# A change to a kernel

A Trainium2 kernel in raw Bass for eight cores. Each change is traced through the code before it is run; then its result is given, and at the end why.

## The inputs

From the reference program:

~~~python
kernel_name = 'mk_adj_resnorm_d1_adj_r2_5cf552'
_drawn_inputs = setup_inputs
def setup_inputs(seed: int=0):
    np.random.seed(seed)
    _w = jnp.asarray
    def _rec_inputs():
        import jax
        import jax.numpy as jnp
        _gk = jax.random.key(seed)
        x = 7.22e-05 + 1 * jax.random.normal(jax.random.fold_in(_gk, 1), (8, 1024, 512), jnp.float32)
        _a = jax.random.bernoulli(jax.random.fold_in(_gk, 2), 0.00390625, (1024, 1024))
        _a = jnp.logical_or(_a, jnp.eye(1024, dtype=bool))
        _af = _a.astype(jnp.float32)
        adj = _af
        return (x, adj)
    x, adj = _rec_inputs()
    def _L0_gnn_setup():
        import jax, jax.numpy as jnp
        import numpy as np
        EPS = 1e-08
        def _row_stochastic_causal(A, causal_mask):
            A = A * causal_mask
            deg = jnp.maximum(A.sum(axis=-1, keepdims=True), EPS)
            return A / deg
        key = jax.random.key(seed)
        k = jax.random.split(key, 5)
        B, N, D = (4, 1024, 512)
        s = 1.0 / np.sqrt(D)
        h = jax.random.normal(k[0], (B, N, D), dtype=jnp.float32)
        W_lang = jax.random.normal(k[1], (D, D), dtype=jnp.float32) * s
        W_grav = jax.random.normal(k[2], (D, D), dtype=jnp.float32) * s
        W_V = jax.random.normal(k[3], (D, D), dtype=jnp.float32) * s
        W_O = jax.random.normal(k[4], (D, D), dtype=jnp.float32) * s
        causal_mask = jnp.tril(jnp.ones((N, N), dtype=jnp.float32))
        gate_logit = jnp.zeros((), jnp.float32)
        log_sigma = jnp.zeros((), jnp.float32)
        return {'h': h, 'causal_mask': causal_mask, 'W_lang': W_lang, 'W_grav': W_grav, 'W_V': W_V, 'W_O': W_O, 'gate_logit': gate_logit, 'log_sigma': log_sigma}
    _L0_gnn_all = _L0_gnn_setup()
    _L0_gnn_in = {k: v for k, v in _L0_gnn_all.items() if k in ('W_lang', 'W_grav', 'W_V', 'W_O', 'gate_logit', 'log_sigma')}
    del _L0_gnn_all
    return {'x': x, 'adj': adj, 'L0_gnn_W_lang': _L0_gnn_in['W_lang'], 'L0_gnn_W_grav': _L0_gnn_in['W_grav'], 'L0_gnn_W_V': _L0_gnn_in['W_V'], 'L0_gnn_W_O': _L0_gnn_in['W_O'], 'L0_gnn_gate_logit': _L0_gnn_in['gate_logit'], 'L0_gnn_log_sigma': _L0_gnn_in['log_sigma']}
def setup_inputs(seed=0):
    import zlib
    import numpy as np
    out = dict(_drawn_inputs(seed))
    spreads = {}
    factors = {}
    for name, (base, spread) in spreads.items():
        noise = np.random.default_rng([zlib.crc32(name.encode()), seed]).standard_normal(out[name].shape)
        drawn = base * np.exp(spread * noise) if base else spread * noise
        out[name] = jnp.asarray(drawn.astype(out[name].dtype))
    for name, factor in factors.items():
        out[name] = (out[name] * factor).astype(out[name].dtype)
    return out
~~~

## The kernel

This version passes the check below. Parts that the changes do not touch are left out, as marked.

~~~python
from contextlib import ExitStack
import concourse.bass as bass
from concourse import mybir
P = 128
F32 = mybir.dt.float32
F16 = mybir.dt.float16
U32 = mybir.dt.uint32
ALU = mybir.AluOpType
ACT = mybir.ActivationFunctionType
AX_X = mybir.AxisListType.X
CORES = 8
EPS = 1e-8
# ... lines 13 to 16 left out
BANK = 512
BANKS = 8
DMA = 16
WARM_UP = 12
HI, LO = 0, 1
L, G = 0, 1
WL, WG, WV, WO, WVO = range(5)
def program(nc, x, xT, adj, WlT, Wg_blocks, Wv, WoT, gate_logit, log_sigma, y):
    N, D = x.shape
    NT = N // P
    DC = D // P
    HALVES = N // BANK
    UPPER = NT * (NT - 1) // 2
    DIAG = 2 * UPPER
    row_base = [sum(NT - 1 - r for r in range(i)) for i in range(NT)]
    HALF = NT // 2
    halves = [slice(h * BANK, (h + 1) * BANK) for h in range(HALVES)]
# ... lines 34 to 37 left out
    pieces_of = [[p for p, piece in enumerate(w_pieces) if piece[0] == n] for n in range(5)]
    setup_jobs = [("raw", (L, c, 0)) for c in range(DC)] + [("z", (L, c, 1)) for c in range(DC)]
    setup_jobs += [("z", (G, c, h)) for h in (1, 0) for c in range(DC)] + [("wvo", i) for i in range(DC)]
    SETUP = len(setup_jobs)
# ... lines 42 to 44 left out
    def zs_to(n):
        return min(n + 1, ZS)
    SETUP_BANKS = 7
    TOP_BANK = 7
    top_after = {11: "vo"}
    w_top_after = {8: (WV,), 9: (WO,)}
    scale_after = {11: ("vo", WV, WO + 1)}
    hi_after = {3: pieces_of[WG], 11: pieces_of[WV], 12: pieces_of[WO]}
    tops = {name: n + 1 for n, name in enumerate(("l", "x", "g", "vo", "wvo"))}
# ... lines 54 to 68 stand in the diff
    normalise_in_row = [()] * 5 + [(0,), (1,), (2,)]
    out_banks = [4, 5] * (NT // 2)
    def rest(in_row):
        return range(in_row[LAST][-1] + 1, NT)
    with ExitStack() as ctx:
        def sb(name, shape, dt=F32):
            return ctx.enter_context(nc.sbuf_tensor(name, shape, dt))
        def signal(name):
            return ctx.enter_context(nc.semaphore(name))
        banks = ctx.enter_context(nc.psum_tensor("banks", [P, BANKS, BANK], F32))
# ... lines 79 to 88 stand in the diff
        wvo = sb("wvo", [P, 2, DC, D], F16)
        ident = sb("ident", [P, P])
        xT32 = sb("xT32", [P, HALVES, DC, BANK])
        xs = sb("xs", [P, 2, DC, N], F16)
        z = [sb("zl", [P, 2, DC, N], F16), sb("zg", [P, 2, DC, N], F16)]
        vo = sb("vo", [P, 2, NT, D], F16)
        low_l = sb("low_l", [P, HALF * NT + HALF * HALF, P])
        low_g_late = sb("low_g_late", [P, HALF * HALF, P])
        acc = [sb("acc_l", [P, LAST, P]), sb("acc_g", [P, LAST, P])]
        rn_b = sb("rn_b", [P, N])
        nsq_b = sb("nsq_b", [P, N])
# ... lines 100 to 106 stand in the diff
        wscale = sb("wscale", [P, 5])
        wtmp = sb("wtmp", [P, 6])
        xpart = sb("xpart", [P, len(x_pieces)])
        xmax = sb("xmax", [P, 1])
        xtop = sb("xtop", [P, 1])
        sx = sb("sx", [P, 1])
        xtmp = sb("xtmp", [P, 1])
        fraw = sb("fraw", [P, 1])
        gate = sb("gate", [P, 1])
# ... lines 116 to 128 left out
        ones = sb("ones", [P, 1])
        coef = sb("coef", [P, NT, 2])
        stats = sb("stats", [P, NT, 2, 6])
        mv = sb("mv", [P, NT, 2])
        lnp = sb("lnp", [P, NT, 3])
        x_loaded = [signal(f"x_piece{n}_loaded") for n in range(len(x_pieces))]
        wl_loaded = [signal(f"wl{c}_loaded") for c in range(DC)]
        w_loaded = {n: [signal(f"w{n}_half{h}_loaded") for h in range(2)] for n in (WG, WV, WO)}
# ... lines 137 to 148 stand in the diff
        x_hi = [signal(f"x_half{h}_hi") for h in range(HALVES)]
        w_hi = signal("w_hi")
        scalars_exp = signal("scalars_exp")
        proj_hi = signal("proj_hi")
# ... lines 153 to 159 stand in the diff
        scale_ready = signal("scale_ready")
        w_lo = signal("w_lo")
        proj_drained = signal("proj_drained")
        gram_drained = [signal("gram_l_drained"), signal("gram_g_drained")]
        spread_read = signal("spread_read")
        sq_ready = signal("sq_ready")
        nsq_ready = signal("nsq_ready")
        rn_ready = signal("rn_ready")
        low_g_ready = signal("low_g_ready")
        row_g_ready = signal("row_g_ready")
        coef_ready = signal("coef_ready")
# ... lines 171 to 177 stand in the diff
        vec_link = signal("vec_link")
        ident_zero = signal("ident_zero")
        ident_ready = signal("ident_ready")
        halves_ready = signal("halves_ready")
        wl_scaled = signal("wl_scaled")
        wl_lo = signal("wl_lo")
        x_scaled = signal("x_scaled")
        x_lo = [signal(f"x_half{h}_lo") for h in range(HALVES)]
# ... lines 186 to 196 left out
        rows = flat(xs, "p h c n -> p (h c n)").bitcast(F32).rearrange("p (t d) -> p t d", t=NT)
# ... lines 198 to 204 left out
        def low_columns(k, i):
            runs = [(slice(0, min(i + 1, HALF)), low_blocks[k][0][:, i:min(i, HALF - 1) * NT + i + 1:NT, :])]
            if i >= HALF:
                runs.append((slice(HALF, i + 1),
                             low_blocks[k][1][:, i - HALF:(i - HALF) * HALF + i - HALF + 1:HALF, :]))
            return runs
        def low_diagonal(k):
            return [(slice(0, HALF), low_blocks[k][0][:, 0:(HALF - 1) * (NT + 1) + 1:NT + 1, :]),
                    (slice(HALF, NT), low_blocks[k][1][:, 0:HALF * HALF:HALF + 1, :])]
        def mask_up(i):
            return mask[:, row_base[i]:row_base[i] + LAST - i, :]
        def mask_low(i):
            return mask[:, UPPER + row_base[i]:UPPER + row_base[i] + LAST - i, :]
        def tiles(row):
            return row.rearrange("p (t q) -> p t q", q=P)
# ... lines 220 to 226 stand in the diff
        w32 += [flat(vo, "p h t d -> p (h t d)").bitcast(F32)[:, 0:DC * D].rearrange("p (c e) -> p c e", c=DC),
                flat(low_g_late, "p s q -> p (s q)").rearrange("p (c e) -> p c e", c=DC)]
        def in_parts(t):
            return t.rearrange("p (h c e) -> p h c e", h=2, c=DC)
        wv_s = in_parts(low_l_flat.bitcast(F16)[:, 0:2 * DC * D])
        wo_s = in_parts(flat(vo, "p h t d -> p (h t d)")[:, 2 * DC * D:4 * DC * D])
        w_split = [wl, wg, wv_s, wo_s, wvo]
        kt = [flat(w, "p h c e -> p (h c e)").rearrange("p (s h t q) -> p s h t q", s=2, h=2, t=NT)[:, s]
              for w in (wl, wg) for s in range(2)]
        assert len(kt) == KT_SLOTS
        def kt_part(i, part, columns):
            return kt[i % KT_SLOTS][:, part, columns, :]
        last_in_bank = [max(n for n in range(SETUP) if n % SETUP_BANKS == b) for b in range(SETUP_BANKS)]
        def setup_bank(n):
            return banks[:, n % SETUP_BANKS, :]
        def z_part(k, part, c, h):
            return z[k][:, part, c, halves[h]]
        def top_ps(column):
            return banks[:, TOP_BANK, column * P:(column + 1) * P]
        y_rows = y.rearrange("(t p) d -> t p d", p=P)
        halves_of_d = [slice(0, D // 2), slice(D // 2, D)]
        last_out = [banks[:, out_banks[LAST], :], banks[:, 0, :]]
        block = ctx.enter_context(nc.Block())
        @block.sync
        def _(sp):
            for c in range(DC):
                sp.dma_start(w32[WL][:, c, :], WlT[c * P:(c + 1) * P, :]).then_inc(wl_loaded[c], DMA)
            sp.wait_ge(x_loaded[-2], DMA)
            for n, src in ((WG, Wg_blocks.rearrange("c p d e -> p c (d e)")),
                           (WV, Wv.rearrange("(c p) e -> p c e", p=P)), (WO, WoT.rearrange("(c p) e -> p c e", p=P))):
                for h in range(2):
                    chunks = slice(h * DC // 2, (h + 1) * DC // 2)
                    sp.dma_start(w32[n][:, chunks, :], src[:, chunks, :]).then_inc(w_loaded[n][h], DMA)
# ... lines 260 to 270 stand in the diff
            sp.wait_ge(y_stored, DMA * (NT + 1))
        @block.tensor
        def _(pe):
            def three_passes(out, left, right, done, x_half=None, w_part=None, right_part=None, between=None):
                passes = [(c, a, b) for a, b in ((HI, HI), (HI, LO), (LO, HI)) for c in range(DC)]
                if x_half is not None:
                    passes = [(c, a, b) for c in range(DC) for a, b in ((HI, HI), (LO, HI), (HI, LO))]
                for n, (c, a, b) in enumerate(passes):
                    if x_half is not None and a == HI:
                        pe.wait_ge((x_hi, x_lo)[b][x_half], c + 1)
                    if w_part is not None and (a, b) == (HI, HI) and c == 0:
                        pe.wait_ge(w_hi, w_part + 1)
                    if w_part is not None and (a, b) == (LO, HI) and c == 0:
# ... lines 284 to 286 left out
                    if between is not None:
                        between(n, len(passes))
                    last = nc.tensor.matmul(out, left(a, c), right(b, c), start=(n == 0), stop=(n == len(passes) - 1))
# ... lines 290 to 296 left out
            def v_job(t, between=None):
                if t < 2:
                    bank_free(last_in_bank[4 + t])
                else:
                    pe.wait_ge(proj_drained, ZS + t - 1)
                three_passes(proj[t % 2], lambda a, d: xs[:, a, d, t * P:(t + 1) * P],
                             lambda a, d: wvo[:, a, d, :], proj_ready, right_part=pieces_of[WVO][0] if t == 0 else None,
                             between=between)
            def spread(n, column, ready):
                pe.wait_ge(ready, 1)
                if n > 0:
                    pe.wait_ge(spread_read, HALVES * n)
                for h in range(HALVES):
                    for t in range(BANK // P):
                        col = column[:, h * BANK // P + t:h * BANK // P + t + 1]
                        last = nc.tensor.transpose(row_ps[h][:, t * P:(t + 1) * P], col.broadcast_to([P, P]), ident[:])
                    last.then_inc(spread_ready, 1)
            def gram_passes(pieces, tokens, k):
                for c in range(DC):
                    for n, (l, r) in enumerate(((HI, HI), (HI, LO), (LO, HI))):
# ... lines 317 to 320 left out
            def diagonal(k):
                for b in range(HALVES):
                    bank_free(last_in_bank[GRAM_BANKS[k] + b])
                for t in range(NT):
                    if k == G and t == NT - 2:
                        spread_top("wvo")
                    cols = slice(t * P, (t + 1) * P)
                    last = gram_passes([(cols, cols)], cols, k)
                last.then_inc(gram_ready[k], 1)
            def gram_row(i, k):
                pe.wait_ge(gram_drained[k], i + 1 if i < HALF else i)
                place = gram_cols(i)
                pieces = [(max(place.start, h * BANK), min(place.stop, (h + 1) * BANK)) for h in range(HALVES)]
                shift = (i + 1) * P - place.start
                gram_passes([(slice(a, e), slice(a + shift, e + shift)) for a, e in pieces if a < e],
                            slice(i * P, (i + 1) * P), k).then_inc(gram_ready[k], 1)
            def degrees(i):
                if i == 0:
                    pe.wait_ge(low_l_ready, 1)
                    pe.wait_ge(low_g_ready, 1)
                    pe.wait_ge(spread_read, 2 * HALVES)
# ... lines 342 to 378 stand in the diff
                    last = nc.tensor.matmul(out, left[:, a, j, :], vo[:, b, j, cols],
                                            start=(n == 0), stop=(n == len(passes) - 1))
                last.then_inc(out_ready, 1)
            def out_row(i, between=None):
                pe.wait_ge(proj_drained, ZS + NT)
                before = [r for r in range(i) if out_banks[r] == out_banks[i]]
                if before:
                    pe.wait_ge(out_drained, before[-1] + 1)
                if i < LAST:
                    out_product(i, banks[:, out_banks[i], :], slice(0, D), between)
                else:
                    pe.wait_ge(gram_drained[G], NT)
                    for part in range(2):
                        out_product(i, last_out[part][:, 0:D // 2], halves_of_d[part])
            def left_first_half():
                for d in range(DC):
                    pe.wait_ge(wl_loaded[d], DMA)
                    pe.wait_ge(x_loaded[d], DMA)
                    for c in range(DC):
                        last = nc.tensor.matmul(setup_bank(c), w32[WL][:, d, c * P:(c + 1) * P], xT32[:, 0, d, :],
                                                start=(d == 0), stop=(d == DC - 1))
                        if d == DC - 1:
                            last.then_inc(proj_ready, 1)
# ... lines 402 to 405 left out
            def left_second_half():
                for d in range(DC):
                    for n, (a, b) in enumerate(((HI, HI), (LO, HI), (HI, LO))):
                        if b == HI:
                            pe.wait_ge((w_hi, wl_lo)[a], d + 1)
                        if a == HI:
                            pe.wait_ge((x_hi, x_lo)[b][1], d + 1)
                        for c in range(DC):
# ... lines 414 to 418 left out
                            if d == DC - 1 and n == 2:
                                last.then_inc(proj_ready, 1)
                        if (d, n) == (2, 0):
                            spread_top("g")
            def z_job(n, k, c, h):
                x_half = h if n == G_FROM + DC else None
                w_part = pieces_of[WG][c // 2] if n < G_FROM + DC else None
                three_passes(setup_bank(n), lambda a, d: wg[:, a, c, d * P:(d + 1) * P],
                             lambda a, d: xs[:, a, d, halves[h]], proj_ready, x_half=x_half, w_part=w_part)
            maxima_of = {"l": wmax[:, WL:WL + 1], "x": xmax[:], "g": wmax[:, WG:WG + 1], "vo": wmax[:, WV:WO + 1],
                         "wvo": wmax[:, WVO:WVO + 1]}
            def spread_top(name):
                maxima = maxima_of[name]
                pe.wait_ge(top_found, tops[name])
                for column in range(maxima.shape[1]):
                    last = nc.tensor.transpose(top_ps(column), maxima[:, column:column + 1].broadcast_to([P, P]), ident[:])
                last.then_inc(top_spread, 1)
            pe.wait_ge(ident_ready, 1)
            for n in range(WARM_UP):
                nc.tensor.transpose(row_ps[0][:, n % (BANK // P) * P:(n % (BANK // P) + 1) * P], ident[:], ident[:])
            left_first_half()
            left_second_half()
            for n, (what, job) in enumerate(setup_jobs):
# ... lines 442 to 444 left out
                if what == "wvo":
                    if job == 0:
                        pe.wait_ge(w_lo, pieces_of[WO][-1] - DC + 1)
                    three_passes(setup_bank(n), lambda a, c: wv_s[:, a, c, job * P:(job + 1) * P],
                                 lambda a, c: wo_s[:, a, c, :], proj_ready)
                else:
                    z_job(n, *job)
                if n in top_after:
                    spread_top(top_after[n])
            pe.wait_ge(proj_drained, ZS)
            diagonal(G)
            diagonal(L)
            spread(0, nsq, nsq_ready)
            for t in range(V_FIRST):
                v_job(t)
# ... lines 460 to 484 stand in the diff
        def _(act):
            for n, (h, c0, c1) in enumerate(x_pieces):
                nc.scalar.dma_start(xT32[:, h, c0:c1, :], xT[h, :, c0:c1, :]).then_inc(x_loaded[n], DMA)
            def split_x(h, c):
                scale = sx[:] if h == 1 else 1.0
                nc.scalar.activation(xs[:, HI, c, halves[h]], xT32[:, h, c, :], ACT.Identity,
                                     scale=scale).then_inc(x_hi[h], 1)
            def split_w(piece):
                n, c0, c1 = w_pieces[piece]
                nc.scalar.activation(w_split[n][:, HI, c0:c1, :], w32[n][:, c0:c1, :], ACT.Identity,
                                     scale=wscale[:, n:n + 1]).then_inc(w_hi, 1)
            def z_hi(n, job):
                act.wait_ge(proj_ready, n + 1)
                if n < RAW:
                    last = nc.scalar.activation(z_part(job[0], HI, *job[1:]), setup_bank(n), ACT.Identity, scale=fraw[:])
                else:
                    last = nc.scalar.copy(z_part(job[0], HI, *job[1:]), setup_bank(n))
# ... lines 502 to 506 left out
            for n, (what, job) in enumerate(setup_jobs):
                if n < RAW:
                    split_x(1, n)
                if what == "wvo":
                    act.wait_ge(proj_ready, n + 1)
                    nc.scalar.copy(w32[WVO][:, job, :], setup_bank(n)).then_inc(proj_hi, 1)
                else:
                    z_hi(n, job)
# ... lines 515 to 523 left out
                if n == G_FROM:
                    act.wait_ge(scalars_loaded, 2 * DMA)
                    nc.scalar.activation(gtmp[:, 0:1], gate[:], ACT.Exp, scale=-1.0)
                    nc.scalar.activation(gtmp[:, 1:2], lsig[:], ACT.Exp).then_inc(scalars_exp, 1)
            def v_hi(t):
                act.wait_ge(proj_ready, SETUP + t + 1)
                nc.scalar.copy(vo[:, HI, t, :], proj[t % 2]).then_inc(proj_hi, 1)
            def diagonal_exponents():
                act.wait_ge(gram_drained[G], 1)
                for _, run in low_diagonal(G):
                    last = nc.scalar.activation(run, run, ACT.Exp, scale=bc[:, 3:4])
                last.then_inc(exp_done, 1)
            def exponent(i):
                act.wait_ge(gram_drained[G], i + 2)
                part = e_row[:, i % 2, 0:(LAST - i) * P]
                nc.scalar.activation(part, part, ACT.Exp, scale=bc[:, 3:4]).then_inc(exp_done, 1)
            def scale_exponent(i):
                act.wait_ge(coef_ready, i + 1)
                part = e_row[:, i % 2, 0:(LAST - i) * P]
                nc.scalar.activation(part, part, ACT.Identity, scale=coef[:, i, G:G + 1]).then_inc(e_scaled, 1)
            def copy_coef(i):
# ... lines 545 to 560 stand in the diff
                for columns, run in low_columns(L, i):
                    last = nc.scalar.copy(kt_part(i, HI, columns), run)
                last.then_inc(low_hi, 1)
            def normalise(i):
                act.wait_ge(ln_ready, i + 1)
                nc.scalar.activation(rows[:, i, :], rows[:, i, :], ACT.Identity, scale=lnp[:, i, 1:2],
                                     bias=lnp[:, i, 2:3]).then_inc(y_ready, 1)
            act.wait_ge(scale_ready, scales["wvo"])
            split_w(pieces_of[WVO][0])
            v_hi(0)
            v_hi(1)
            diagonal_exponents()
# ... lines 573 to 591 stand in the diff
                    normalise(r)
            low_column(LAST)
            for r in rest(normalise_in_row)[:-1]:
                normalise(r)
        @block.vector
        def _(dve):
            links = [0]
            def link(ins):
# ... lines 600 to 615 left out
            def x_top_piece(n):
                h, c0, c1 = x_pieces[n]
                dve.wait_ge(x_loaded[n], DMA)
# ... lines 619 to 623 left out
            def w_top_half(n, h):
                dve.wait_ge(w_loaded[n][h], DMA)
                return top_of(wpart[:, n % 3, h:h + 1],
                              w32[n][:, h * DC // 2:(h + 1) * DC // 2, :].rearrange("p c e -> p (c e)"))
            def w_scale(name, n0, n1):
                cols = slice(n0, n1)
# ... lines 630 to 632 left out
            def split_w(piece):
                dve.wait_ge(w_hi, piece + 1)
                n, c0, c1 = w_pieces[piece]
                nc.vector.scalar_tensor_tensor(w_split[n][:, LO, c0:c1, :], w32[n][:, c0:c1, :], wscale[:, n:n + 1],
                                               w_split[n][:, HI, c0:c1, :], ALU.mult, ALU.subtract).then_inc(w_lo, 1)
            def z_lo(n, job):
                dve.wait_ge(proj_hi, n + 1)
                lo, hi = z_part(job[0], LO, *job[1:]), z_part(job[0], HI, *job[1:])
                if n < RAW:
                    last = nc.vector.scalar_tensor_tensor(lo, setup_bank(n), fraw[:], hi, ALU.mult, ALU.subtract)
                else:
                    last = nc.vector.tensor_tensor(lo, setup_bank(n), hi, ALU.subtract)
                last.then_inc(proj_drained, 1)
            def split_x(c):
                dve.wait_ge(x_hi[1], c + 1)
                nc.vector.scalar_tensor_tensor(xs[:, LO, c, halves[1]], xT32[:, 1, c, :], sx[:], xs[:, HI, c, halves[1]],
                                               ALU.mult, ALU.subtract).then_inc(x_lo[1], 1)
            dve.wait_ge(ident_ready, 1)
            for c in range(DC):
                dve.wait_ge(wl_loaded[c], DMA)
# ... lines 653 to 677 left out
            for n, (what, job) in enumerate(setup_jobs):
                if n < RAW:
                    continue
                if what != "wvo":
                    z_lo(n, job)
# ... lines 683 to 699 left out
                if what == "wvo":
                    dve.wait_ge(proj_hi, n + 1)
                    last = top_of(wpart[:, WVO % 3, job:job + 1], w32[WVO][:, job, :])
# ... lines 703 to 715 left out
            def squares(k, scratch):
                dve.wait_ge(gram_ready[k], 1)
                prod = tiles(scratch[:].rearrange("p s n -> p (s n)")[:, 0:N])
                eye = ident[:].unsqueeze(1).broadcast_to([P, NT, P])
                link(nc.vector.tensor_tensor(prod, tiles(gram[k]), eye, ALU.mult))
                return nc.vector.tensor_reduce(sq[:, k, :], prod, AX_X, ALU.add)
            def unspread(n, to):
                for h in range(HALVES):
                    dve.wait_ge(spread_ready, HALVES * n + h + 1)
                    nc.vector.tensor_copy(to[:, h * BANK:(h + 1) * BANK], row_ps[h]).then_inc(spread_read, 1)
            def v_lo(t):
                dve.wait_ge(proj_hi, SETUP + t + 1)
                nc.vector.tensor_tensor(vo[:, LO, t, :], proj[t % 2], vo[:, HI, t, :],
                                        ALU.subtract).then_inc(proj_drained, 1)
            def low_l_diagonal():
                for t, run in low_diagonal(L):
                    last = nc.vector.scalar_tensor_tensor(run, tiles(gram[L])[:, t, :], 0.0,
                                                          mask[:, DIAG + t.start:DIAG + t.stop, :], ALU.max, ALU.mult)
                last.then_inc(gram_drained[L], 1)
            def diagonal_distances():
                for t, run in low_diagonal(G):
                    for n in range(HALF):
                        i = t.start + n
                        last = nc.vector.scalar_tensor_tensor(run[:, n, :], gram[G][:, i * P:(i + 1) * P], nsq[:, i:i + 1],
                                                              nsq_b[:, i * P:(i + 1) * P], ALU.add, ALU.add)
                last.then_inc(gram_drained[G], 1)
            def low_g_diagonal():
                dve.wait_ge(exp_done, 1)
                for t, run in low_diagonal(G):
# ... lines 745 to 747 left out
            def distances(i):
                dve.wait_ge(gram_ready[G], i + 2)
                nc.vector.scalar_tensor_tensor(e_row[:, i % 2, 0:(LAST - i) * P], gram[G][:, gram_cols(i)], nsq[:, i:i + 1],
                                               nsq_b[:, (i + 1) * P:], ALU.add, ALU.add).then_inc(gram_drained[G], 1)
            def mask_g(i):
                dve.wait_ge(exp_done, i + 2)
                row = tiles(e_row[:, i % 2, 0:(LAST - i) * P])
                nc.vector.scalar_tensor_tensor(low_row(G, i), row, 1.0, mask_low(i), ALU.min,
                                               ALU.mult).then_inc(low_g_ready, 1)
                nc.vector.scalar_tensor_tensor(row, row, 1.0, mask_up(i), ALU.min, ALU.mult,
                                               accum_out=row_deg[:, i, G:G + 1]).then_inc(row_g_ready, 1)
            def mask_l(i):
                dve.wait_ge(gram_ready[L], i + 2)
                dve.wait_ge(rmask_ready, i + 1)
                row = tiles(gram[L][:, gram_cols(i)])
                nc.vector.scalar_tensor_tensor(tiles(a_row[:, i % 2, 0:(LAST - i) * P]), row, 0.0,
                                               tiles(rmask[:, 0:(LAST - i) * P]), ALU.max, ALU.mult,
                                               accum_out=row_deg[:, i, L:L + 1])
                nc.vector.scalar_tensor_tensor(low_row(L, i), row, 0.0, mask_low(i), ALU.max,
                                               ALU.mult).then_inc(gram_drained[L], 1)
            def coefficients(i):
                if i < LAST:
                    dve.wait_ge(gram_drained[L], i + 2)
                    dve.wait_ge(row_g_ready, i + 1)
                dve.wait_ge(deg_ready, i + 1)
                for k in (L, G):
                    last = nc.vector.tensor_scalar(total[:, i, k:k + 1], deg_ps[:, k:k + 1], row_deg[:, i, k:k + 1],
                                                   floor[:, i, k:k + 1], ALU.add, ALU.max)
                link(last)
                link(nc.vector.reciprocal(dinv_ps, total[:, i, :]))
                nc.vector.tensor_tensor(coef[:, i, :], dinv_ps, fixed[:, 0:2], ALU.mult).then_inc(coef_ready, 1)
            def form_k(i):
                dve.wait_ge(e_scaled, i + 1)
# ... lines 781 to 796 stand in the diff
                dve.wait_ge(low_l_scaled, i + 1)
                dve.wait_ge(low_g_scaled, i + 1)
                for (_, run), (_, other) in zip(low_columns(L, i), low_columns(G, i)):
                    last = nc.vector.tensor_tensor(run, run, other, ALU.add)
                last.then_inc(low_added, 1)
            def residual(i):
                parts = [(banks[:, out_banks[i], :], slice(0, D))]
                if i == LAST:
                    parts = [(last_out[n][:, 0:D // 2], halves_of_d[n]) for n in range(2)]
                if i == 0:
                    dve.wait_ge(rows_loaded, DMA)
                for n, (src, cols) in enumerate(parts):
                    dve.wait_ge(out_ready, i + n + 1)
                    nc.vector.scalar_tensor_tensor(rows[:, i, cols], src, bc[:, 4:5], rows[:, i, cols],
                                                   ALU.mult, ALU.add).then_inc(out_drained, 1)
                    dve.wait_ge(out_drained, i + n + 1)
                    last = nc.vector.bn_stats(stats[:, i, n, :], rows[:, i, cols])
# ... lines 814 to 818 left out
            link(squares(G, e_row))
            nc.vector.tensor_scalar(nsq[:], sq[:, G, :], -0.5, None, ALU.mult).then_inc(nsq_ready, 1)
            dve.wait_ge(nsq_ready, 1)
            split_w(pieces_of[WVO][0])
            squares(L, a_row).then_inc(sq_ready, 1)
            low_l_diagonal()
            unspread(0, nsq_b)
            dve.wait_ge(spread_read, HALVES)
# ... lines 827 to 832 left out
            nc.vector.tensor_scalar(floor[:, :, L], norm[:], EPS, None, ALU.mult)
            v_lo(1)
            low_g_diagonal()
            v_lo(2)
            distances(0)
            unspread(1, rn_b)
            mask_g(0)
            for i in range(NT):
# ... lines 841 to 848 stand in the diff
                    distances(i + 1)
                if i < LAST:
                    form_k(i)
                if i + 1 < LAST:
# ... lines 853 to 864 stand in the diff
            add_low(LAST)
            for r in rest(residual_in_row):
                residual(r)
            dve.wait_ge(ln_ready, NT)
            for cols in halves_of_d:
                nc.vector.tensor_scalar(rows[:, LAST, cols], rows[:, LAST, cols], mv[:, LAST, 0:1], lnp[:, LAST, 1:2],
                                        ALU.subtract, ALU.mult).then_inc(y_half_ready, 1)
        @block.gpsimd
        def _(pool):
            nc.gpsimd.memset(ident[:], 0.0).then_inc(ident_zero, 1)
# ... lines 875 to 877 left out
            nc.gpsimd.memset(row_deg[:, LAST, :], 0.0)
            nc.gpsimd.memset(mhalf[:], -0.5).then_inc(halves_ready, 1)
            pool.wait_ge(ident_zero, 1)
            nc.gpsimd.affine_select(out=ident[:], in_=ident[:], compare_op=ALU.not_equal, fill=1.0, base=0,
# ... lines 882 to 886 left out
            for c in range(DC):
                pool.wait_ge(wl_scaled, c + 1)
                pool.wait_ge(w_hi, pieces_of[WL][c] + 1)
                nc.gpsimd.tensor_tensor(wl[:, LO, c, :], w32[WVO][:, c, :], wl[:, HI, c, :],
                                        ALU.subtract).then_inc(wl_lo, 1)
            pool.wait_ge(proj_ready, RAW)
# ... lines 893 to 896 left out
            for c in range(DC):
                pool.wait_ge(x_scaled, c + 1)
                pool.wait_ge(x_hi[0], c + 1)
                nc.gpsimd.tensor_tensor(xs[:, LO, c, halves[0]], xT32[:, 0, c, :], xs[:, HI, c, halves[0]],
                                        ALU.subtract).then_inc(x_lo[0], 1)
            pool.wait_ge(mask_loaded, DMA)
# ... lines 903 to 907 left out
            def masked_norms(i):
                pool.wait_ge(gram_drained[L], i + 1)
                row = slice(0, (LAST - i) * P)
                nc.gpsimd.tensor_tensor(rmask[:, row], mask_up(i).rearrange("p t q -> p (t q)"), rn_b[:, (i + 1) * P:],
                                        ALU.mult).then_inc(rmask_ready, 1)
            def low_l_norms(i):
                pool.wait_ge(gram_drained[L], i + 2)
                row = low_row(L, i)
                nc.gpsimd.tensor_scalar(row, row, rn[:, i:i + 1], 1.0, ALU.mult, ALU.mult).then_inc(low_l_ready, 1)
            def accumulate(i, k):
                pool.wait_ge((low_l_ready, low_g_ready)[k], i + 2)
                if i == 0:
                    for t, run in low_diagonal(k):
                        cols = slice(max(t.start, 1), t.stop)
                        last = nc.gpsimd.tensor_tensor(acc[k][:, cols.start - 1:cols.stop - 1, :],
                                                       low_blocks[k][0][:, cols, :], run[:, cols.start - t.start:, :], ALU.add)
                else:
                    pool.wait_ge(acc_ready[k], i)
                    last = nc.gpsimd.tensor_tensor(acc[k][:, i:, :], acc[k][:, i:, :], low_row(k, i), ALU.add)
                last.then_inc(acc_ready[k], 1)
# ... lines 928 to 934 stand in the diff
                pool.wait_ge(low_hi, i + 1)
                for columns, run in low_columns(L, i):
                    last = nc.gpsimd.tensor_tensor(kt_part(i, LO, columns), run, kt_part(i, HI, columns), ALU.subtract)
                last.then_inc(low_lo, 1)
            def layer_norm(i):
                pool.wait_ge(mv_ready, i + 1)
                nc.gpsimd.tensor_scalar(lnp[:, i, 0:1], mv[:, i, 1:2], LN_EPS, 1.0, ALU.add,
                                        ALU.mult).then_inc(pool_link, 1)
                pool.wait_ge(pool_link, 2 * i + 1)
                power = nc.gpsimd.tensor_tensor(lnp[:, i, 1:2], lnp[:, i, 0:1], mhalf[:], ALU.pow)
                if i == LAST:
# ... lines 946 to 954 left out
            nc.gpsimd.tensor_tensor(norm[:], sq[:, L, :], half[:], ALU.pow).then_inc(norm_ready, 1)
            pool.wait_ge(gram_drained[L], 1)
            pool.wait_ge(rn_ready, 1)
            for t, run in low_diagonal(L):
                last = nc.gpsimd.tensor_tensor(run, run, rn[:, t].unsqueeze(2).broadcast_to([P, HALF, P]), ALU.mult)
            last.then_inc(low_l_ready, 1)
            pool.wait_ge(spread_read, 2 * HALVES)
            masked_norms(0)
            accumulate(0, G)
            for i in range(NT):
                if i + 1 < LAST:
                    masked_norms(i + 1)
                if i < LAST:
                    low_l_norms(i)
                    accumulate(i, L)
                if i + 1 < LAST:
                    accumulate(i + 1, G)
# ... lines 972 to 976 left out
            split_low(LAST)
            for r in rest(residual_in_row):
                layer_norm(r)
def kernel(x, adj, L0_gnn_W_lang, L0_gnn_W_grav, L0_gnn_W_V, L0_gnn_W_O, L0_gnn_gate_logit, L0_gnn_log_sigma):
# ... lines 981 to 984 left out
    B, N, D = x.shape
# ... lines 986 to 988 left out
    NT = N // P
    tiles = np.asarray(adj).reshape(NT, P, NT, P).transpose(0, 2, 1, 3)
    pairs = [(i, j) for i in range(NT) for j in range(i + 1, NT)]
    adj_tiles = np.ascontiguousarray(np.stack(
        [tiles[i, j] for i, j in pairs] + [tiles[j, i].T for i, j in pairs] + [tiles[i, i].T for i in range(NT)], axis=1))
# ... lines 994 to 1002 left out
    per_core = [{
        "x": np.ascontiguousarray(x[core]),
        "xT": np.ascontiguousarray(x[core].reshape(N // BANK, BANK, D // P, P).transpose(0, 3, 2, 1)),
# ... lines 1006 to 1010 left out
    y = nc.dram_tensor("y", (N, D), F32, kind="ExternalOutput").ap()
# ... lines 1012 to 1014 left out
~~~

## The check

Each version is built for the chip and then run in the instruction-level simulator with its race detector on. The run must end, and the outputs must be finite and agree with the reference within bounds. A version can fail by a data race, a semaphore race, a deadlock, NaN or inf, wrong values, a read of memory that it has not written, or a refusal by the build. The simulator fills memory that was never written with NaN and refuses most reads of bytes that still belong to an earlier tile.

## Change 1, to the kernel above

~~~diff
--- before.py
+++ after.py
@@ -54,15 +54,9 @@
     scales = tops
     LAST = NT - 1
     GRAM_BANKS = (2, 0)
-    turn_jobs = [(i, j, min(j + BANK // P, NT)) for i in range(LAST) for j in range(i + 1, NT, BANK // P)]
-    turns_of = [[n for n, job in enumerate(turn_jobs) if job[0] == i] for i in range(NT)]
-    def late_turns(i):
-        return turns_of[i - 1][1:] if i > 0 else []
-    def turns_to(i):
-        return sum(len(turns) for turns in turns_of[:i + 1])
     V_FIRST = 3
-    v_before_turn = [(3,), (5,)] + [()] * (NT - 2)
-    v_around_turn = [(4,), (6,), (7,)] + [()] * (NT - 3)
+    v_before = [(3,), (5,)] + [()] * (NT - 2)
+    v_around = [(4,), (6,), (7,)] + [()] * (NT - 3)
     KT_SLOTS = 4
     out_in_row = [()] * 3 + [(0,), (1,), (2,), (3,), (4,)]
     residual_in_row = [()] * 4 + [(0,), (1,), (2,), (3,)]
@@ -79,10 +73,9 @@
         gram = [banks[:, b:b + 2, :].rearrange("p b n -> p (b n)") for b in GRAM_BANKS]
         proj = [banks[:, 4, :], banks[:, 5, :]]
         row_ps = [banks[:, 6, :], banks[:, 7, :]]
-        turn_ps = banks[:, 6, :]
-        deg_ps = banks[:, 7, 0:2]
-        dinv_ps = banks[:, 7, 2:4]
-        spread_ps = banks[:, 7, 2 * P:4 * P]
+        deg_ps = banks[:, 6, 0:2]
+        dinv_ps = banks[:, 6, 2:4]
+        spread_ps = banks[:, 7, 0:2 * P]
         mask = sb("mask", [P, NT * NT, P])
         wl = sb("wl", [P, 2, DC, D], F16)
         wg = sb("wg", [P, 2, DC, D], F16)
@@ -100,7 +93,8 @@
         rmask = sb("rmask", [P, N - P])
         a_row = sb("a_row", [P, 2, N - P])
         e_row = sb("e_row", [P, 2, N - P])
-        coef_b = sb("coef_b", [P, 2, 2, P])
+        coef_b = sb("coef_b", [P, 2, P])
+        k_row = sb("k_row", [P, 2, N - P], F16)
         wpart = sb("wpart", [P, 3, DC])
         wmax = sb("wmax", [P, 5])
         wtop = sb("wtop", [P, 5])
@@ -137,12 +131,12 @@
         scalars_loaded = signal("scalars_loaded")
         mask_loaded = signal("mask_loaded")
         rows_loaded = signal("rows_loaded")
+        turned = [[signal(f"row{i}_{part}_turned") for i in range(LAST)] for part in ("hi", "lo")]
         y_stored = signal("y_stored")
         proj_ready = signal("proj_ready")
         top_spread = signal("top_spread")
         gram_ready = [signal("gram_l_ready"), signal("gram_g_ready")]
         spread_ready = signal("spread_ready")
-        turn_ready = signal("turn_ready")
         deg_ready = signal("deg_ready")
         coef_spread = signal("coef_spread")
         out_ready = signal("out_ready")
@@ -153,7 +147,7 @@
         exp_done = signal("exp_done")
         e_scaled = signal("e_scaled")
         coef_b_ready = signal("coef_b_ready")
-        turn_hi = signal("turn_hi")
+        k_hi_ready = signal("k_hi_ready")
         low_hi = signal("low_hi")
         y_ready = signal("y_ready")
         top_found = signal("top_found")
@@ -171,7 +165,7 @@
         low_l_scaled = signal("low_l_scaled")
         low_added = signal("low_added")
         k_formed = signal("k_formed")
-        turn_drained = signal("turn_drained")
+        k_lo_ready = signal("k_lo_ready")
         out_drained = signal("out_drained")
         mv_ready = signal("mv_ready")
         y_half_ready = signal("y_half_ready")
@@ -220,7 +214,7 @@
         def gram_cols(i):
             if i < HALF:
                 return slice((i + 1) * P, N)
-            start = (i + 1) % 2 * BANK
+            start = i % 2 * BANK
             return slice(start, start + (LAST - i) * P)
         low_l_flat = flat(low_l, "p s q -> p (s q)")
         w32 = [low_l_flat[:, n * DC * D:(n + 1) * DC * D].rearrange("p (c e) -> p c e", c=DC) for n in (WL, WG, WV)]
@@ -260,11 +254,23 @@
             sp.dma_start(gate[:], gate_logit.broadcast_to([P, 1])).then_inc(scalars_loaded, DMA)
             sp.dma_start(lsig[:], log_sigma.broadcast_to([P, 1])).then_inc(scalars_loaded, DMA)
             sp.dma_start(mask[:], adj).then_inc(mask_loaded, DMA)
-            sp.wait_ge(proj_ready, SETUP + NT)
-            sp.dma_start(rows, x.rearrange("(t p) d -> p t d", p=P)).then_inc(rows_loaded, DMA)
-            for i in range(LAST):
+            def turn(i, part):
+                sp.wait_ge((k_hi_ready, k_lo_ready)[part], i + 1)
+                if i >= KT_SLOTS:
+                    sp.wait_ge(out_ready, i - KT_SLOTS + 1)
+                sp.dma_start_transpose(kt_part(i, part, slice(i + 1, NT)),
+                                       k_row[:, part, 0:(LAST - i) * P]).then_inc(turned[part][i], DMA)
+            def store(i):
                 sp.wait_ge(y_ready, i + 1)
                 sp.dma_start(y_rows[i], rows[:, i, :]).then_inc(y_stored, DMA)
+            for i in range(NT):
+                if i < LAST:
+                    turn(i, HI)
+                    turn(i, LO)
+                for r in normalise_in_row[i]:
+                    store(r)
+            for r in rest(normalise_in_row)[:-1]:
+                store(r)
             for n, cols in enumerate(halves_of_d):
                 sp.wait_ge(y_half_ready, n + 1)
                 sp.dma_start(y_rows[LAST][:, cols], rows[:, LAST, cols]).then_inc(y_stored, DMA)
@@ -342,37 +348,31 @@
                 else:
                     for k in (L, G):
                         pe.wait_ge(acc_ready[k], i)
-                    pe.wait_ge(coef_b_ready, i)
+                    pe.wait_ge(coef_ready, i)
                 for k in (L, G):
                     tile = acc[k][:, i - 1, :] if i > 0 else low_blocks[k][0][:, 0, :]
                     last = nc.tensor.matmul(deg_ps[:, k:k + 1], tile, ones[:], start=True, stop=True)
                 last.then_inc(deg_ready, 1)
             def spread_coef(i):
                 pe.wait_ge(coef_ready, i + 1)
+                if i > 0:
+                    pe.wait_ge(coef_b_ready, i)
+                    pe.wait_ge(low_l_scaled, i)
                 for k in (L, G):
                     last = nc.tensor.transpose(spread_ps[:, k * P:(k + 1) * P],
                                                coef[:, i, k:k + 1].broadcast_to([P, P]), ident[:])
                 last.then_inc(coef_spread, 1)
-            def turn(n):
-                i, start, end = turn_jobs[n]
-                pe.wait_ge(k_formed, i + 1)
-                if n > 0:
-                    pe.wait_ge(turn_drained, n)
-                else:
-                    pe.wait_ge(spread_read, 2 * HALVES)
-                for j in range(start, end):
-                    last = nc.tensor.transpose(turn_ps[:, (j - start) * P:(j - start + 1) * P],
-                                               a_row[:, i % 2, (j - i - 1) * P:(j - i) * P], ident[:])
-                last.then_inc(turn_ready, 1)
             def out_product(i, out, cols, between=None):
                 left = kt[i % KT_SLOTS]
                 passes = [(j, a, b) for a, b in ((HI, HI), (HI, LO), (LO, HI)) for j in range(NT)]
                 for n, (j, a, b) in enumerate(passes):
                     if n == 0:
-                        pe.wait_ge(turn_hi, turns_to(i))
+                        if i < LAST:
+                            pe.wait_ge(turned[HI][i], DMA)
                         pe.wait_ge(low_hi, i + 1)
                     if n == 2 * NT:
-                        pe.wait_ge(turn_drained, turns_to(i))
+                        if i < LAST:
+                            pe.wait_ge(turned[LO][i], DMA)
                         pe.wait_ge(low_lo, i + 1)
                     if between is not None:
                         between(n, len(passes))
@@ -460,25 +460,20 @@
             gram_row(0, G)
             spread(1, rn, rn_ready)
             for i in range(NT):
-                def turning(n, passes):
+                def spreading(n, passes):
                     if n == passes // 2:
                         spread_coef(i)
-                    if n == 3 * passes // 4:
-                        for first in turns_of[i][:1]:
-                            turn(first)
                 if i < LAST:
                     gram_row(i, L)
-                for n in late_turns(i):
-                    turn(n)
                 degrees(i)
                 if i + 1 < LAST:
                     gram_row(i + 1, G)
-                for t in v_before_turn[i]:
+                for t in v_before[i]:
                     v_job(t)
-                for t in v_around_turn[i]:
-                    v_job(t, between=turning)
+                for t in v_around[i]:
+                    v_job(t, between=spreading)
                 for r in out_in_row[i]:
-                    out_row(r, between=turning)
+                    out_row(r, between=spreading)
             for r in rest(out_in_row):
                 out_row(r)
         @block.scalar
@@ -545,16 +540,16 @@
                 act.wait_ge(coef_spread, i + 1)
                 if i >= 2:
                     act.wait_ge(low_added, i - 1)
-                nc.scalar.copy(coef_b[:, i % 2].rearrange("p k q -> p (k q)"), spread_ps).then_inc(coef_b_ready, 1)
+                nc.scalar.copy(coef_b[:, i % 2, :], spread_ps[:, G * P:(G + 1) * P]).then_inc(coef_b_ready, 1)
             def slot_free(i):
                 if i >= KT_SLOTS:
                     act.wait_ge(out_ready, i - KT_SLOTS + 1)
-            def turned(n):
-                i, start, end = turn_jobs[n]
-                slot_free(i)
-                act.wait_ge(turn_ready, n + 1)
-                nc.scalar.copy(kt_part(i, HI, slice(start, end)),
-                               tiles(turn_ps[:, 0:(end - start) * P])).then_inc(turn_hi, 1)
+            def row_hi(i):
+                act.wait_ge(k_formed, i + 1)
+                if i > 0:
+                    act.wait_ge(turned[HI][i - 1], DMA)
+                part = slice(0, (LAST - i) * P)
+                nc.scalar.copy(k_row[:, HI, part], a_row[:, i % 2, part]).then_inc(k_hi_ready, 1)
             def low_column(i):
                 slot_free(i)
                 act.wait_ge(low_added, i + 1)
@@ -573,19 +568,19 @@
             v_hi(2)
             exponent(0)
             for i in range(NT):
-                for n in late_turns(i):
-                    turned(n)
                 if i < LAST:
                     scale_exponent(i)
                 if i + 1 < LAST:
                     exponent(i + 1)
-                for t in v_before_turn[i]:
+                if i < LAST:
+                    row_hi(i)
+                for t in v_before[i]:
                     v_hi(t)
                 copy_coef(i)
-                for n in turns_of[i][:1]:
-                    turned(n)
-                for t in v_around_turn[i]:
+                for t in v_around[i]:
                     v_hi(t)
+                    if t == LAST:
+                        nc.scalar.dma_start(rows, x.rearrange("(t p) d -> p t d", p=P)).then_inc(rows_loaded, DMA)
                 if i > 0:
                     low_column(i - 1)
                 for r in normalise_in_row[i]:
@@ -781,16 +776,18 @@
                 part = slice(0, (LAST - i) * P)
                 nc.vector.scalar_tensor_tensor(a_row[:, i % 2, part], a_row[:, i % 2, part], coef[:, i, L:L + 1],
                                                e_row[:, i % 2, part], ALU.mult, ALU.add).then_inc(k_formed, 1)
-            def turned(n):
-                i, start, end = turn_jobs[n]
-                dve.wait_ge(turn_hi, n + 1)
-                nc.vector.tensor_tensor(kt_part(i, LO, slice(start, end)), tiles(turn_ps[:, 0:(end - start) * P]),
-                                        kt_part(i, HI, slice(start, end)), ALU.subtract).then_inc(turn_drained, 1)
+            def row_lo(i):
+                dve.wait_ge(k_hi_ready, i + 1)
+                if i > 0:
+                    dve.wait_ge(turned[LO][i - 1], DMA)
+                part = slice(0, (LAST - i) * P)
+                nc.vector.tensor_tensor(k_row[:, LO, part], a_row[:, i % 2, part], k_row[:, HI, part],
+                                        ALU.subtract).then_inc(k_lo_ready, 1)
             def scale_low(i):
                 dve.wait_ge(low_l_ready, i + 1)
                 dve.wait_ge(coef_b_ready, i + 1)
                 for t, run in low_columns(L, i):
-                    factor = coef_b[:, i % 2, L, :].unsqueeze(1).broadcast_to([P, t.stop - t.start, P])
+                    factor = spread_ps[:, L * P:(L + 1) * P].unsqueeze(1).broadcast_to([P, t.stop - t.start, P])
                     last = nc.vector.tensor_tensor(run, run, factor, ALU.mult)
                 last.then_inc(low_l_scaled, 1)
             def add_low(i):
@@ -841,8 +838,6 @@
                 if i < LAST:
                     mask_l(i)
                 coefficients(i)
-                for n in late_turns(i):
-                    turned(n)
                 for r in residual_in_row[i][:1]:
                     residual(r)
                 if i + 1 < LAST:
@@ -853,12 +848,12 @@
                     mask_g(i + 1)
                 if i > 0:
                     add_low(i - 1)
-                for t in v_before_turn[i]:
+                for t in v_before[i]:
                     v_lo(t)
-                for n in turns_of[i][:1]:
-                    turned(n)
+                if i < LAST:
+                    row_lo(i)
                 scale_low(i)
-                for t in v_around_turn[i]:
+                for t in v_around[i]:
                     v_lo(t)
                 for r in residual_in_row[i][1:]:
                     residual(r)
@@ -928,7 +923,7 @@
             def scale_low(i):
                 pool.wait_ge(coef_b_ready, i + 1)
                 for t, run in low_columns(G, i):
-                    factor = coef_b[:, i % 2, G, :].unsqueeze(1).broadcast_to([P, t.stop - t.start, P])
+                    factor = coef_b[:, i % 2, :].unsqueeze(1).broadcast_to([P, t.stop - t.start, P])
                     last = nc.gpsimd.tensor_tensor(run, run, factor, ALU.mult)
                 last.then_inc(low_g_scaled, 1)
             def split_low(i):
~~~

### Trace

1. Hunks in diff order.
   - Turn job tables go; `v_before` and `v_around` keep their job tuples.
   - `turn_ps` goes; `deg_ps`, `dinv_ps` move to bank 6, `spread_ps` to bank 7 columns 0 to 255.
   - `coef_b` halves to [P,2,P]; new `k_row` [P,2,896] F16.
   - Semaphores: `turned[part][i]` (14), `k_hi_ready`, `k_lo_ready` replace the three turn signals.
   - `gram_cols` for i >= 4 starts at `i % 2 * BANK`.
   - SP: transposing DMAs from `k_row` into `kt`, stores interleaved; the rows load leaves SP.
   - PE: `degrees` waits `coef_ready`; `spread_coef` gains two waits; `turn` goes; `out_product` waits `turned`.
   - ACT: `row_hi`, a smaller `copy_coef`, rows load after `v_hi(7)`.
   - DVE: `row_lo`; `scale_low` reads PSUM. Pool: `coef_b` index.

2. Gram banks, NT=8, HALF=4. Row 3 uses 512..1023, row 4 now 0..383, row 5 512..767, row 6 0..127. `gram_row` waits `gram_drained[k], i + 1 if i < HALF else i`. The count is 1 after the diagonal and r+2 after row r. Row 4 waits 4, so row 2, which spans both banks, is drained; row 3 may still be read, but in the other bank. Row 5 waits 5 (row 3 drained, same bank); row 6 waits 6 (row 4). Does removing PE's `k_formed` wait expose a row? Under the old parity rows 3 and 4 would share a bank; the new parity separates them. For row 4, shift is 640-0, so source columns 640..1023 are right. The last output half in bank 0 waits `gram_drained[G], NT`, which is 1+7=8, so row 6 is drained.

3. Bank 6. PE writes `deg_ps`; DVE reads it after `deg_ready`, writes `dinv_ps` and reads it in the op that increments `coef_ready`. `degrees(i)` waits `coef_ready, i`, so the previous row's last access is complete. For i=0, `spread_read, 2 * HALVES` closes the `row_ps[0]` reads. The Trainium skill forbids two engines on one bank and quadrant together; these waits alternate PE and DVE.

4. Bank 7. `spread_coef(i)` writes both halves. ACT reads the G half after `coef_spread`. DVE reads the L half after `coef_b_ready, i + 1`, which ACT's copy increments, so ACT and DVE do not meet. The next writer waits `coef_b_ready, i` and `low_l_scaled, i`. For i=0 the earlier `degrees(0)` wait covers `row_ps[1]`. DVE's `tensor_tensor(run, run, factor)` has only one PSUM input, and Pool still reads SBUF `coef_b`. Reuse of that slot waits `low_added, i - 1`, reached after `low_g_scaled` for row i-2.

5. `k_row` is single buffered. Could row 1 overwrite row 0? `row_hi(1)` waits `turned[HI][0], DMA`, so the DMA read has finished. DVE's `row_lo(0)` also reads the HI half; `row_hi(1)` waits `k_formed, 2`, from `form_k(1)`, behind `row_lo(0)` on DVE's strict FIFO. `row_lo(1)` waits `turned[LO][0]`. Each `turned` semaphore gets one increment of 16, so no other DMA can fill its count.

6. `a_row[i % 2]`: ACT's `row_hi(i)` reads after `k_formed, i + 1`. The next writer is `mask_l(i+2)` on DVE, later than `row_lo(i)`, which waits `k_hi_ready, i + 1`. ACT's read is therefore done.

7. `kt` slots. The first four lie on `wl` and `wg`. SP reaches them through `k_hi_ready`, `k_formed`, `coef_ready`, `deg_ready`, so after PE's setup matmuls. Row 4 reuses slot 0 and waits `out_ready, 1`; row 6 waits 3. Low columns 0..i come from ACT and Pool, columns i+1..7 from the DMA, so they are disjoint. PE waits `turned[HI][i]` and `low_hi` at n=0, and the LO pair at n=16, where LO passes begin. Row 7 has no turned columns.

8. The transpose operands. Source row 0 is [128,896] F16, destination [128,7,128]; row 6 is [128,128] to [128,1,128]. By the Trainium skill the X-bar needs a 2-byte dtype, an SBUF destination, partitions in multiples of 16 and an HWDGE issuer; all hold, and kt offsets are multiples of 256 bytes. All transposes come from SP, so there is one transposing stream. The block form wanted is out[p,t,q] = in[q,128t+p]; the Trainium skill does not say how the call maps three dimensions, and the shapes fit that reading.

9. The rows load overwrites `xs`. ACT issues it after `v_hi(7)`, whose `proj_ready, SETUP + 8` covers PE's last `xs` read. `t == LAST` is met once, in `v_around[2]`. `residual(0)` still waits `rows_loaded`.

10. Deadlock. Row 0: DVE `form_k(0)`, ACT `row_hi(0)`, SP HI, then DVE `row_lo(0)` and SP LO; ACT row 1 needs only that first HI. Middle: `turn(4)` needs `out_row(0)`, in PE row 3, which needs `low_hi, 1` from ACT row 1. SP's `store(0)` sits between `turn(5)` and `turn(6)`. It needs ACT row 5's `normalise(0)`, from DVE row 4's residual, from `out_row(0)`; none needs `turn(6)`. Last: `turn(6)` needs `out_row(2)` in PE row 5, whose `spread_coef(5)` needs `coefficients(5)`, early in DVE row 5. Row 7: `scale_low(7)` needs `spread_coef(7)` inside `out_row(4)`, which needs `turned[..][4]`, already issued. Store counts remain 7 rows plus 2 halves, 9 = NT+1.

11. Space. Large tensors in bytes: mask 32768; wl, wg, wvo 24576; ident 512; xT32 16384; xs 16384; z 32768; vo 16384; low_l 24576; low_g_late 8192; acc 7168; rn_b and nsq_b 8192; rmask 3584; a_row and e_row 14336; coef_b 1024; k_row 3584. The sum is 210432. The usable space is about 208 KiB, about 212,800, leaving about 2,400. Visible small tensors take roughly 0.8 KiB, stats 384 the largest. Declarations in lines 116 to 128 are left out; the names used from them (`sq`, `row_deg`, `total`, `floor` at 64 each, the rest about 32 or less) suggest about 0.5 KiB. The printed uses fit, narrowly.

12. The riskiest new access is the DMA transpose out of single-buffered `k_row`, closed by `act.wait_ge(turned[HI][i - 1], DMA)` and its LO counterpart. Remaining doubt lies in the call's three-dimensional destination and about 1 KiB of slack in SBUF. Banks, slots and waits all close, so the forecast is a pass.

Verdict before the run: it passes the check (chance of passing: 77 in 100).

### Result

The version passed the check. It also gave the right result on a Trainium2 chip.

## Why change 1 passed

A near version failed with a data race:

~~~text
PsumBankConflict: PSUM bank conflict (core 0): PE WRITE(banks) and the earlier DVE READ(banks) both use PSUM bank 1, partitions 0-31, and nothing orders them: the earlier instruction is DVE instruction #154 and engine PE is only synchronized with DVE instructions through #153.
[cut]
~~~

From that version to this one:

~~~diff
--- before.py
+++ after.py
@@ -215,5 +215,5 @@
             if i < HALF:
                 return slice((i + 1) * P, N)
-            start = (i + 1) % 2 * BANK
+            start = i % 2 * BANK
             return slice(start, start + (LAST - i) * P)
         low_l_flat = flat(low_l, "p s q -> p (s q)")
~~~

The easiest break is a PSUM bank shared by Gram rows 3 and 4. For G (banks 0 and 1) row 3 fills columns 512 to 1023, bank 1. `gram_row(4, G)` waits only `gram_drained[G]` at 4: the diagonal plus rows 0 to 2. The wait leaves row 3's reader, `distances(3)`, possibly still running.

`start = i % 2 * BANK` puts row 4 at columns 0 to 383, bank 0, which row 2's drain has freed. Rows 5 and 6 wait for rows 3 and 4, the last users of their banks.

The near version's `(i + 1) % 2` puts row 4 in bank 1. Its message names a PE write and a DVE read there; the pair is likely `gram_row(4, G)` and `distances(3)`. PE is ordered through DVE #153, likely the `coef_ready` multiply of `coefficients(2)` that `degrees(3)` waits for; `distances(3)` comes next on DVE.

The old parity also stood in the earlier passing kernel. There `turn` of row 2 waited `k_formed, i + 1`, that is 3, and DVE runs `distances(3)` before `form_k(2)`. This change removes `turn` and that wait, and `degrees(3)` no longer waits `coef_b_ready` at 3, which comes from ACT's `copy_coef(2)`, behind the wait of `exponent(3)` for `distances(3)`. The rule, bank by bank ordering of two engines, is in the Trainium skill's PSUM page and in the message.

The trace in hindsight. The forecast was right. Step 2 decided it: it asked what removing PE's `k_formed` wait exposes, and closed rows 3 and 4 by the new parity.

Step 10 is false in "ACT row 1 needs only that first HI": `row_hi(1)` also waits `act.wait_ge(k_formed, i + 1)` at 2, from `form_k(1)`, which follows `row_lo(0)` on DVE. No cycle results.

Step 8's three-dimensional destination was a guess, and step 11's size for the left-out declarations was another. The build and the right result on the chip settle both; the 210432 byte sum recounts.

To carry over. When a change removes a block of instructions on one engine, list the waits that left with it, and check whether any later PSUM write on that engine relied on them to follow another engine's read of the same bank.
